# Softmax denominators in the attention block: reciprocals transposed compactly and broadcast through DRAM, with new layouts, buffers and schedule slots

A Trainium2 kernel in raw Bass, reviewed for correctness before it was run.

## The reference

~~~python
import numpy as np
import jax
import jax.numpy as jnp
def _softmax(x, axis=-1):
    return jax.nn.softmax(x, axis=axis)
def _gelu(x):
    return jax.nn.gelu(x, approximate=True)
def _silu(x):
    return jax.nn.silu(x)
def _sigmoid(x):
    return jax.nn.sigmoid(x)
def _layernorm(x, axis=-1, eps=1e-05):
    m = jnp.mean(x, axis=axis, keepdims=True)
    v = jnp.var(x, axis=axis, keepdims=True)
    return (x - m) / jnp.sqrt(v + eps)
def _scatter_add(tgt, idx, src, axis=0):
    return tgt.at[idx].add(src)
def _segment_sum(src, seg, n):
    return jax.ops.segment_sum(src, seg, n)
kernel_name = 'mk_prb_d1_jaxref_r8_336b27'
def setup_inputs(seed: int=0):
    np.random.seed(seed)
    _w = jnp.asarray
    def _L0_attn_setup():
        import jax, jax.numpy as jnp
        import numpy as np
        EPS = 1e-06
        def _rmsnorm(x, scale):
            var = jnp.mean(jnp.square(x), axis=-1, keepdims=True)
            return x * jax.lax.rsqrt(var + EPS) * scale
        key = jax.random.key(seed)
        ks = jax.random.split(key, 6)
        B, S, D, H, Dh = (2, 256, 128, 16, 64)
        x = jax.random.normal(ks[0], (B, S, D), dtype=jnp.float32)
        norm_scale = jnp.ones((D,), dtype=jnp.float32)
        wq = jax.random.normal(ks[1], (D, H, Dh), dtype=jnp.float32) / np.sqrt(D)
        wk = jax.random.normal(ks[2], (D, H, Dh), dtype=jnp.float32) / np.sqrt(D)
        wv = jax.random.normal(ks[3], (D, H, Dh), dtype=jnp.float32) / np.sqrt(D)
        w_out = jax.random.normal(ks[4], (H, Dh, D), dtype=jnp.float32) / np.sqrt(H * Dh)
        b_out = jnp.zeros((D,), dtype=jnp.float32)
        return {'x': x, 'norm_scale': norm_scale, 'wq': wq, 'wk': wk, 'wv': wv, 'w_out': w_out, 'b_out': b_out}
    _L0_attn_in = _L0_attn_setup()
    def _L0_ffn_setup():
        import jax, jax.numpy as jnp
        import numpy as np
        EMB, HID, E, TOPK = (128, 512, 8, 2)
        key = jax.random.key(seed)
        ks = jax.random.split(key, 10)
        s = 0.02
        return {'x': jax.random.normal(ks[0], (4, 256, EMB), jnp.float32), 'rw1': s * jax.random.normal(ks[1], (EMB, HID), jnp.float32), 'rb1': jnp.zeros((HID,), jnp.float32), 'rw2': s * jax.random.normal(ks[2], (HID, E), jnp.float32), 'rb2': jnp.zeros((E,), jnp.float32), 'w1': s * jax.random.normal(ks[3], (E, EMB, HID), jnp.float32), 'b1': jnp.zeros((E, HID), jnp.float32), 'w2': s * jax.random.normal(ks[4], (E, HID, EMB), jnp.float32), 'b2': jnp.zeros((E, EMB), jnp.float32)}
    _L0_ffn_in = _L0_ffn_setup()
    _d = {'L0_attn_x': _L0_attn_in['x'], 'L0_attn_norm_scale': _L0_attn_in['norm_scale'], 'L0_attn_wq': _L0_attn_in['wq'], 'L0_attn_wk': _L0_attn_in['wk'], 'L0_attn_wv': _L0_attn_in['wv'], 'L0_attn_w_out': _L0_attn_in['w_out'], 'L0_attn_b_out': _L0_attn_in['b_out'], 'L0_ffn_rw1': _L0_ffn_in['rw1'], 'L0_ffn_rb1': _L0_ffn_in['rb1'], 'L0_ffn_rw2': _L0_ffn_in['rw2'], 'L0_ffn_rb2': _L0_ffn_in['rb2'], 'L0_ffn_w1': _L0_ffn_in['w1'], 'L0_ffn_b1': _L0_ffn_in['b1'], 'L0_ffn_w2': _L0_ffn_in['w2'], 'L0_ffn_b2': _L0_ffn_in['b2']}
    _x0 = _d['L0_attn_x']
    _d['L0_attn_x'] = jax.random.normal(jax.random.fold_in(jax.random.key(seed), 1), (16, 512, 128), dtype=_x0.dtype)
    del _x0
    return _d
def reference(L0_attn_x, L0_attn_norm_scale, L0_attn_wq, L0_attn_wk, L0_attn_wv, L0_attn_w_out, L0_attn_b_out, L0_ffn_rw1, L0_ffn_rb1, L0_ffn_rw2, L0_ffn_rb2, L0_ffn_w1, L0_ffn_b1, L0_ffn_w2, L0_ffn_b2):
    def _L0_attn_ref(x, norm_scale, wq, wk, wv, w_out, b_out):
        import jax, jax.numpy as jnp
        import numpy as np
        EPS = 1e-06
        def _rmsnorm(x, scale):
            var = jnp.mean(jnp.square(x), axis=-1, keepdims=True)
            return x * jax.lax.rsqrt(var + EPS) * scale
        dtype = x.dtype
        softmax_dtype = jnp.float32
        h = _rmsnorm(x, norm_scale)
        q = jnp.einsum('bsd,dhe->bshe', h, wq)
        k = jnp.einsum('bsd,dhe->bshe', h, wk)
        v = jnp.einsum('bsd,dhe->bshe', h, wv)
        head_dim = q.shape[-1]
        scale = head_dim ** (-0.5)
        q = (q * scale).astype(softmax_dtype)
        kf = k.astype(softmax_dtype)
        weights = jnp.einsum('bqhd,bkhd->bhqk', q, kf)
        weights = jax.nn.softmax(weights, axis=-1).astype(dtype)
        new_vals = jnp.einsum('bhqk,bkhd->bqhd', weights, v).astype(dtype)
        out = jnp.einsum('bqhe,hed->bqd', new_vals, w_out) + b_out
        return out
    def _L0_ffn_ref(x, rw1, rb1, rw2, rb2, w1, b1, w2, b2):
        import jax, jax.numpy as jnp
        import numpy as np
        EMB, HID, E, TOPK = (128, 512, 8, 2)
        B, S, D = x.shape
        logits = jax.nn.silu(jnp.einsum('bsd,dh->bsh', x, rw1) + rb1)
        logits = jnp.einsum('bsh,he->bse', logits, rw2) + rb2
        k_logits, k_index = jax.lax.top_k(logits, TOPK)
        k_prob = jax.nn.softmax(k_logits, axis=-1)
        xf = x.reshape(B * S, D)
        k_index_f = k_index.reshape(B * S, TOPK)
        k_prob_f = k_prob.reshape(B * S, TOPK)
        out = jnp.zeros_like(xf)
        for e in range(E):
            we = jnp.sum(jnp.where(k_index_f == e, k_prob_f, 0.0), axis=-1)
            h = jax.nn.silu(xf @ w1[e] + b1[e]) @ w2[e] + b2[e]
            out = out + we[:, None] * h
        return out.reshape(B, S, D)
    x = L0_attn_x
    xn = _layernorm(x, axis=-1)
    x = x + _L0_attn_ref(xn, L0_attn_norm_scale, L0_attn_wq, L0_attn_wk, L0_attn_wv, L0_attn_w_out, L0_attn_b_out) + _L0_ffn_ref(xn, L0_ffn_rw1, L0_ffn_rb1, L0_ffn_rw2, L0_ffn_rb2, L0_ffn_w1, L0_ffn_b1, L0_ffn_w2, L0_ffn_b2)
    return x
_drawn_inputs = setup_inputs
def setup_inputs(seed=0):
    import zlib
    import numpy as np
    out = dict(_drawn_inputs(seed))
    spreads = {'L0_attn_norm_scale': (1.0, 0.2),
     'L0_attn_b_out': (0.0, 0.1),
     'L0_ffn_rb1': (0.0, 0.277),
     'L0_ffn_rb2': (0.0, 0.1),
     'L0_ffn_b1': (0.0, 0.46),
     'L0_ffn_b2': (0.0, 0.1)}
    factors = {}
    for name, (base, spread) in spreads.items():
        noise = np.random.default_rng([zlib.crc32(name.encode()), seed]).standard_normal(out[name].shape)
        drawn = base * np.exp(spread * noise) if base else spread * noise
        out[name] = jnp.asarray(drawn.astype(out[name].dtype))
    for name, factor in factors.items():
        out[name] = (out[name] * factor).astype(out[name].dtype)
    return out
~~~

## The kernel before

This version passed the check below.

~~~python
from contextlib import ExitStack
import numpy as np
import concourse.bass as bass
from concourse import mybir
F32 = mybir.dt.float32
F32R = mybir.dt.float32r
ALU = mybir.AluOpType
ACT = mybir.ActivationFunctionType
AX = mybir.AxisListType
P = 128
D = 128
S = 512
H = 16
DH = 64
HP = H // 2
QT = S // P
E = 8
HID = 512
NC = HID // P
SLOTS = H * QT
LAG = 6
NP = 8
NX = 2
BIG = 1.0e30
FILL = [1, 3, 4, 5, 7, 8, 10, 11]
LEAD = 3
VALUES = [5, 7, 9, 11]
WEIGH = [8, 10, 13, 16, 20, 24, 28]
class Queues:
    def __init__(self):
        self.items = {"pe": [], "dve": [], "act": [], "pool": [], "sp": []}
        self.count = {}
        self.value = {}
    def add(self, engine, make, needs=(), name=None, step=1, sem=None):
        key = None
        if name is not None:
            key = sem or (engine + "_" + name[0])
            self.count[key] = self.count.get(key, 0) + step
            self.value[name] = (key, self.count[key])
        self.items[engine].append((make, [self.value[n] for n in needs if n is not None], key, step))
    def emit(self, engine, eng, sems):
        seen = {}
        for make, needs, key, step in self.items[engine]:
            for sem, value in needs:
                if seen.get(sem, 0) < value:
                    eng.wait_ge(sems[sem], value)
                    seen[sem] = value
            ins = make(eng)
            if key is not None:
                ins.then_inc(sems[key], step)
def block_kernel(nc, x, wq, wk, wv, wout, ns, bout, rw1, rb1, rw2, rb2, w1, b1, w2, b2, ident, lower, pick, out):
    NB = x.shape[0] // S
    q = Queues()
    with ExitStack() as ctx:
        def sb(name, shape, dt=F32):
            return ctx.enter_context(nc.sbuf_tensor(name, shape, dt))
        xin = sb("xin", [P, NX, QT, D])
        idn = sb("idn", [P, P])
        low = sb("low", [P, E * E])
        WQ = [sb("WQhi", [P, H * DH], F32R), sb("WQlo", [P, H * DH], F32R)]
        WK = [sb("WKhi", [P, H * DH], F32R), sb("WKlo", [P, H * DH], F32R)]
        WV = [sb("WVhi", [P, H * DH], F32R), sb("WVlo", [P, H * DH], F32R)]
        R1 = [sb("R1hi", [P, HID], F32R), sb("R1lo", [P, HID], F32R)]
        W1 = [sb("W1hi", [P, E * HID], F32R), sb("W1lo", [P, E * HID], F32R)]
        W2 = sb("W2hi", [P, E * NC * D], F32R)
        W2L = sb("W2lo", [P, 2, NC * D], F32R)
        WO = sb("WO", [P, HP, D])
        R2 = sb("R2", [P, NC, 32])
        RB2 = sb("RB2", [P, 1])
        PICK = sb("PICK", [P, E])
        RB1 = sb("RB1", [P, NC])
        B1 = sb("B1", [P, E * NC])
        NS = sb("NS", [P, 1])
        BB = sb("BB", [E, D])
        BO = sb("BO", [P, 1])
        bn = sb("bn", [P, QT, 6])
        mv = sb("mv", [P, QT, 2])
        lnt = sb("lnt", [P, 4, QT])
        sqi = sb("sqi", [P, 2 * QT])
        sqo = sb("sqo", [P, 2 * QT])
        XT = [sb("XThi", [P, S], F32R), sb("XTlo", [P, S], F32R)]
        HT = [sb("HThi", [P, S], F32R), sb("HTlo", [P, S], F32R)]
        V = sb("V", [P, QT, H * DH])
        QS = sb("QS", [P, 4, S], F32R)
        KS = sb("KS", [P, 4, 2, S], F32R)
        PR = sb("PR", [P, NP, S])
        rows = PR[:, 0:2].rearrange("p k (t d) -> p k t d", t=QT)
        C1 = PR[:, 2, 0:QT * E * E].rearrange("p (t a b) -> p t a b", t=QT, a=E)
        C2 = PR[:, 2, QT * E * E:2 * QT * E * E].rearrange("p (t a b) -> p t a b", t=QT, a=E)
        LG4 = PR[:, 3, :]
        NM = sb("NM", [P, 8])
        junk = sb("junk", [1, 4])
        RS = sb("RS", [P, 2, QT, H])
        RI = sb("RI", [P, 2, QT, 2])
        RX = sb("RX", [P, QT, P])
        RB = sb("RB", [P, S])
        PT = sb("PT", [P, 4, QT, S])
        OT = sb("OT", [P, HP, S])
        HS = PT[:, 0:2].rearrange("p a b s -> p (a b) s")
        WEB = PT[:, 2:4].rearrange("p a b s -> p (a b) s")
        HH = [(QS[:, 2, :], QS[:, 3, :]), (KS[:, 2, 0, :], KS[:, 2, 1, :]), (KS[:, 3, 0, :], KS[:, 3, 1, :])]
        LG = sb("LG", [P, QT, E])
        gt = PR[:, 3, 0:8 * QT * E].rearrange("p (k t e) -> p k t e", k=8, t=QT)
        gm = sb("gm", [P, 2, QT])
        WE = sb("WE", [P, 2, QT, E])
        WET = RB[0:E, :]
        acc = RX
        whole = acc[:].rearrange("p t d -> p (t d)")
        w2_lo = nc.dram_tensor("w2_lo", (E, P, NC * D), F32, kind="Internal").ap()
        we_rows = nc.dram_tensor("we_rows", (E, S), F32, kind="Internal").ap()
        bank = [ctx.enter_context(nc.psum_tensor(f"bank{i}", [P, 512], F32)) for i in range(8)]
        SR, TR, GB, OB, MB = [0, 1, 2], [3, 4], 5, 6, 7
        XR = TR + [OB]
        freed = {}
        turn = {"S": 0, "T": 0, "X": 0}
        def ring(name, banks):
            b = banks[turn[name] % len(banks)]
            turn[name] += 1
            return b
        add = q.add
        xv = x.rearrange("(b t p) d -> b p t d", t=QT, p=P)
        ov = out.rearrange("(b t p) d -> b p t d", t=QT, p=P)
        def load(name, dst, src):
            add("sp", lambda e: e.dma_start(dst, src), name=("load", name), step=16, sem="load_" + name)
        def load_x(b):
            add("sp", lambda e: e.dma_start(xin[:, b % NX], xv[b]),
                needs=[("st", b - NX)] if b >= NX else [],
                name=("x", b), step=16, sem=f"x_{b % NX}")
        wq_s = PT[:, 0, 0:2].rearrange("p a b -> p (a b)")
        wk_s = PT[:, 1, 0:2].rearrange("p a b -> p (a b)")
        wv_s = PT[:, 2, 0:2].rearrange("p a b -> p (a b)")
        r1_s = PT[:, 3, 0]
        def stage(n):
            src = (w1 if n < E else w2)[:, n % E * 512:(n % E + 1) * 512]
            add("sp", lambda e: e.dma_start(OT[:, 4 + n % 4, :], src), needs=[split_name(n - 4)] if n >= 4 else [],
                name=("stage", n), step=16, sem=f"stage_{n % 4}")
        def split_name(n):
            return ("wlo", "w1" if n < E else "w2", n % E)
        load_x(0)
        load("id", idn[:], ident)
        load("ns", NS[:], ns)
        load("wq", wq_s, wq)
        load("wk", wk_s, wk)
        load("wv", wv_s, wv)
        load("r1", r1_s, rw1)
        for n in range(4):
            stage(n)
        if NB > 1:
            load_x(1)
        load("low", low[:], lower)
        load("r2", R2[:].rearrange("p a b -> p (a b)"), rw2)
        load("rb2", RB2[:], rb2)
        load("rb1", RB1[:], rb1)
        load("b1", B1[:], b1)
        load("wo", WO[:].rearrange("p a b -> p (a b)"), wout)
        load("b2", BB[0:E, :], b2)
        load("bo", BO[:], bout)
        load("pick", PICK[:], pick)
        def stats(b, part=None):
            if part is None:
                for k in range(8):
                    stats(b, k)
            elif part == 0:
                for t in range(QT):
                    add("dve", lambda e, t=t: e.bn_stats(bn[:, t, :], xin[:, b % NX, t, :]),
                        needs=[("x", b), ("ln", b - 1, "mv") if b else None], name=("ln", b, "bn"))
            elif part == 1:
                for t in range(QT):
                    add("dve", lambda e, t=t: e.bn_aggr(mv[:, t, :], bn[:, t, :]),
                        needs=[("ln", b, "bn"), ("rows", b - 1) if b else None], name=("ln", b, "mv"))
            elif part == 2:
                add("dve", lambda e: e.tensor_scalar(lnt[:, 0, :], mv[:, :, 1], 1e-5, None, ALU.add),
                    needs=[("ln", b, "mv")], name=("ln", b, "a"))
            elif part == 3:
                add("dve", lambda e: e.reciprocal(sqi[:, 0:QT], lnt[:, 0, :]),
                    needs=[("ln", b, "a"), ("sqrt", b - 1) if b else None], name=("ln", b, "ra"))
            elif part == 4:
                add("dve", lambda e: e.tensor_tensor(lnt[:, 1, :], mv[:, :, 1], sqi[:, 0:QT], ALU.mult),
                    needs=[("ln", b, "ra")], name=("ln", b, "ms"))
            elif part == 5:
                add("dve", lambda e: e.tensor_scalar(lnt[:, 2, :], lnt[:, 1, :], 1e-6, None, ALU.add),
                    needs=[("ln", b, "ms")], name=("ln", b, "mse"))
            elif part == 6:
                add("dve", lambda e: e.reciprocal(lnt[:, 3, :], lnt[:, 2, :]),
                    needs=[("ln", b, "mse")], name=("ln", b, "rm"))
            else:
                add("dve", lambda e: e.tensor_tensor(sqi[:, QT:2 * QT], lnt[:, 3, :], sqi[:, 0:QT], ALU.mult),
                    needs=[("ln", b, "rm")], name=("ln", b, "rr"))
        def roots(b):
            add("act", lambda e: e.activation(sqo[:], sqi[:], ACT.Sqrt),
                needs=[("ln", b, "rr"), ("rows", b - 1) if b else None], name=("sqrt", b))
        def make_rows(b, ks=(1, 0)):
            for k in ks:
                for t in range(QT):
                    add("dve", lambda e, k=k, t=t: e.tensor_scalar(
                        rows[:, k, t, :], xin[:, b % NX, t, :], mv[:, t, 0:1], sqo[:, k * QT + t:k * QT + t + 1],
                        ALU.subtract, ALU.mult),
                        needs=[("sqrt", b), ("T", b - 1, SLOTS - 1) if b else None],
                        name=("rows", b) if k == 0 else ("hrows", b))
        def turn_rows(b, k):
            bk = GB if k else MB
            for t in range(QT):
                add("pe", lambda e, t=t: e.transpose(bank[bk][:, t * P:(t + 1) * P], rows[:, k, t, :], idn[:]),
                    needs=[("hrows" if k else "rows", b), ("load", "id"), freed.get(bk)], name=("hT" if k else "xT", b))
            T = HT if k else XT
            name = "hTs" if k else "xTs"
            old = None
            if b:
                old = ("S", b - 1, SLOTS - 1) if k else ("w1", b - 1, E * NC - 1)
            if k:
                add("dve", lambda e: e.tensor_scalar(T[0][:], bank[bk][:], NS[:], None, ALU.mult),
                    needs=[("hT", b), old, ("load", "ns")], name=(name, b, 0))
                add("dve", lambda e: e.scalar_tensor_tensor(T[1][:], bank[bk][:], NS[:], T[0][:],
                                                            ALU.mult, ALU.subtract),
                    needs=[(name, b, 0)], name=(name, b, 1))
            else:
                add("dve", lambda e: e.tensor_copy(T[0][:], bank[bk][:]), needs=[("xT", b), old], name=(name, b, 0))
                add("dve", lambda e: e.tensor_tensor(T[1][:], bank[bk][:], T[0][:], ALU.subtract),
                    needs=[(name, b, 0)], name=(name, b, 1))
            freed[bk] = (name, b, 1)
        def three(e, ps, w, m):
            e.matmul(ps, w[1], m[0], start=True, stop=False)
            e.matmul(ps, w[0], m[1], start=False, stop=False)
            return e.matmul(ps, w[0], m[0], start=False, stop=True)
        def halves(T, *idx):
            return [t[idx] for t in T]
        def preload(b, func):
            add("act", lambda e: e.activation(junk[:, 1:2], junk[:, 0:1], func), needs=[("junk",)])
        def split_weights(name, src, T, n, scale=1.0, on="pool"):
            for c in range(n) if isinstance(n, int) else n:
                s = slice(c * 512, (c + 1) * 512)
                add("act", lambda e, s=s: e.mul(T[0][:, s], src[:, s], scale), needs=[("load", name)], name=("whi", name, c))
                if on == "dve":
                    add("dve", lambda e, s=s: e.scalar_tensor_tensor(
                        T[1][:, s], src[:, s], scale, T[0][:, s], ALU.mult, ALU.subtract),
                        needs=[("whi", name, c)], name=("wlo", name, c))
                    continue
                if scale != 1.0:
                    add("pool", lambda e, s=s: e.tensor_scalar(src[:, s], src[:, s], scale, None, ALU.mult),
                        needs=[("whi", name, c)], name=("wsc", name, c))
                add("pool", lambda e, s=s: e.tensor_tensor(T[1][:, s], src[:, s], T[0][:, s], ALU.subtract),
                    needs=[("whi", name, c), ("wsc", name, c) if scale != 1.0 else None], name=("wlo", name, c))
        def split_chunk(n):
            ex = n % E
            s = slice(ex * 512, (ex + 1) * 512)
            src = OT[:, 4 + n % 4, :]
            hi = (W1[0] if n < E else W2)[:, s]
            lo = W1[1][:, s] if n < E else W2L[:, ex % 2, :]
            add("act", lambda e: e.copy(hi, src), needs=[("stage", n)], name=("whi",) + split_name(n)[1:])
            add("pool", lambda e: e.tensor_tensor(lo, src, hi, ALU.subtract),
                needs=[("whi",) + split_name(n)[1:], ("w2st", ex - 2) if n >= E + 2 else None], name=split_name(n))
            if n >= E:
                add("sp", lambda e: e.dma_start(w2_lo[ex], W2L[:, ex % 2, :].bitcast(F32)),
                    needs=[split_name(n)], name=("w2st", ex), step=16, sem=f"w2st_{ex % 2}")
            if n + 4 < 2 * E:
                stage(n + 4)
        def load_low(m):
            if m < NB * E:
                add("sp", lambda e: e.dma_start(W2L[:, m % 2, :].bitcast(F32), w2_lo[m % E]),
                    needs=[("w2st", E - 2), ("w2st", E - 1), ("w2", (m - 2) // E, (m - 2) % E) if m >= 2 else None],
                    name=("w2lo", m), step=16, sem=f"w2lo_{m % 2}")
        add("dve", lambda e: e.memset(junk[:], 0.5), name=("junk",))
        preload(0, ACT.Sqrt)
        stats(0)
        roots(0)
        make_rows(0, (1,))
        split_weights("wk", wk_s, WK, [0], on="dve")
        split_weights("wq", wq_s, WQ, [0], DH ** -0.5, on="dve")
        turn_rows(0, 1)
        def values(b, ts=range(QT)):
            for t in ts:
                for f in range(2):
                    bk = ring("S", SR)
                    add("pe", lambda e, t=t, f=f, bk=bk: three(
                        e, bank[bk][:], halves(HT, slice(None), slice(t * P, (t + 1) * P)),
                        halves(WV, slice(None), slice(f * 512, (f + 1) * 512))),
                        needs=[("hTs", b, 1), ("wlo", "wv", f), freed.get(bk)], name=("V", b, t, f))
                    eng = "act" if f else "dve"
                    copy = (lambda e, o, i: e.copy(o, i)) if f else (lambda e, o, i: e.tensor_copy(o, i))
                    add(eng, lambda e, t=t, f=f, bk=bk, copy=copy: copy(e, V[:, t, f * 512:(f + 1) * 512], bank[bk][:]),
                        needs=[("V", b, t, f), ("PV", b - 1, HP - 1) if b else None], name=("Vs", f, b, t))
                    freed[bk] = ("Vs", f, b, t)
        def project_pair(b, p, key):
            W, name = (WK, "k") if key else (WQ, "q")
            pb = GB if key or p else MB
            add("pe", lambda e: three(e, bank[pb][:], halves(W, slice(None), slice(p * P, (p + 1) * P)),
                                      halves(HT, slice(None), slice(None))),
                needs=[("hTs", b, 1), ("wlo", "w" + name, p // 4), freed.get(pb)], name=(name, b, p))
            n = b * HP + p
            old = pair_free(n)
            for j in range(2):
                hi, lo, src, own, other, h = pair_tiles(p, key, j)
                add("act", lambda e, hi=hi, src=src: e.copy(hi, src), needs=[(name, b, p), *old], name=(name + "hi", b, p, j))
        def pair_free(n):
            old = [("S", (n - 2) // HP, (n - 2) % HP * 8 + 7)] if n >= 2 else []
            if n % HP == 1 and n > HP:
                old.append(("w2", n // HP - 1, E - 1))
            return old
        def pair_tiles(p, key, j):
            h = (2 * p + j) % 4
            own, other = slice(j * DH, (j + 1) * DH), slice((1 - j) * DH, (2 - j) * DH)
            hi = KS[own, h, 0, :] if key else QS[own, h, :]
            lo = KS[own, h, 1, :] if key else QS[other, h, :]
            return hi, lo, bank[GB if key or p else MB][own, :], own, other, h
        def low_pair(b, p, key):
            name = "k" if key else "q"
            n = b * HP + p
            old = pair_free(n)
            for j in range(2):
                hi, lo, src, own, other, h = pair_tiles(p, key, j)
                add("dve", lambda e, hi=hi, lo=lo, src=src: e.tensor_tensor(lo, src, hi, ALU.subtract),
                    needs=[(name + "hi", b, p, j), *old], name=(name + "lo", b, p, j))
                if key:
                    add("sp", lambda e, h=h, own=own, other=other: e.dma_start(
                        KS[other, h].bitcast(F32), KS[own, h].bitcast(F32)),
                        needs=[(name + "lo", b, p, j), *old], name=("kdup", b, p, j), step=16, sem=f"kdup_{h}")
            freed[GB if key or p else MB] = (name + "lo", b, p, 1)
        def scores(b, i):
            h, t = divmod(i, QT)
            n = b * SLOTS + i
            p, j = divmod(h, 2)
            bk = ring("S", SR)
            def make(e):
                e.matmul(bank[bk][:], QS[:, h % 4, t * P:(t + 1) * P], KS[:, h % 4, 1, :], start=True, stop=False)
                return e.matmul(bank[bk][:], QS[:, h % 4, t * P:(t + 1) * P], KS[:, h % 4, 0, :], start=False, stop=True)
            add("pe", make, needs=[("qlo", b, p, j), ("klo", b, p, j), ("kdup", b, p, j), freed.get(bk)], name=("S", b, i))
            add("dve", lambda e: e.tensor_reduce(NM[:, n % 8:n % 8 + 1], bank[bk][:], AX.X, ALU.max, negate=True),
                needs=[("S", b, i), ("exp", (n - 8) // SLOTS, (n - 8) % SLOTS) if n >= 8 else None],
                name=("max", b, i))
            freed[bk] = ("exp", b, i)
            return bk
        def probs(b, i, bk):
            h, t = divmod(i, QT)
            n = b * SLOTS + i
            need = [("max", b, i)]
            if n >= NP:
                need.append(("T", (n - NP) // SLOTS, (n - NP) % SLOTS))
            if b >= 2:
                need.append(("ri", b - 2, h // 2))
            if b and i == 2:
                need.append(("gate", b - 1, 5))
            if b and i == 3:
                need.append(("gate", b - 1, 16))
            if i < 2:
                need.append(("xT", b))
            add("act", lambda e: e.activation(PR[:, n % NP, :], bank[bk][:], ACT.Exp, bias=NM[:, n % 8:n % 8 + 1],
                                              accum_out=RS[:, b % 2, t, h:h + 1]),
                needs=need, name=("exp", b, i))
        def turn_probs(b, i):
            h, t = divmod(i, QT)
            n = b * SLOTS + i
            bk = ring("T", TR)
            def make(e):
                for j in range(QT):
                    m = e.transpose(bank[bk][:, j * P:(j + 1) * P], PR[:, n % NP, j * P:(j + 1) * P], idn[:])
                return m
            add("pe", make, needs=[("exp", b, i), freed.get(bk)], name=("T", b, i))
            old = []
            m = b * H + h - 4
            if m >= 0:
                old = [("PV", m // H, m % H // 2)]
            if b and h < 2:
                old = [lo_name(b - 1, E * NC - 1), lo_name(b - 1, E * NC - 2), ("lg", b - 1)]
            if b and h in (2, 3):
                old = [("acc", b - 1, E - 1)]
            if b == 0 and h < 4:
                old = [("wlo",) + (("wq", 1), ("wk", 1), ("wv", 1), ("r1", 0))[h]]
            dst = PT[:, h % 4, :, t * P:(t + 1) * P]
            src = bank[bk][:].rearrange("p (j q) -> p j q", j=QT)
            if i % 2:
                add("act", lambda e: e.copy(dst, src), needs=[("T", b, i), *old], name=("PTa", b, h, t))
                freed[bk] = ("PTa", b, h, t)
            else:
                add("dve", lambda e: e.tensor_copy(dst, src), needs=[("T", b, i), *old], name=("PTd", b, h, t))
                freed[bk] = ("PTd", b, h, t)
        def pv(b, p, k):
            def make(e):
                for j in range(2):
                    h = 2 * p + j
                    m = e.matmul(bank[OB][j * DH:(j + 1) * DH, :], V[:, k, h * DH:(h + 1) * DH], PT[:, h % 4, k, :],
                                 start=(k == 0), stop=(k == QT - 1))
                return m
            needs = []
            if k == 0:
                h = 2 * p + 1
                needs = [("PTd", b, h, 2), ("PTa", b, h, 3), ("Vs", 0, b, QT - 1), ("Vs", 1, b, QT - 1), freed.get(OB)]
            add("pe", make, needs=needs, name=("PV", b, p) if k == QT - 1 else None)
        def denominators(b, p):
            n = b * HP + p
            add("dve", lambda e: e.reciprocal(RI[:, n % 2], RS[:, b % 2, :, 2 * p:2 * p + 2]),
                needs=[("exp", b, 8 * p + 7), ("rx", (n - 2) // HP, (n - 2) % HP) if n >= 2 else None],
                name=("ri", b, p))
            add("pool", lambda e: e.tensor_copy(
                RX[:].rearrange("p t (h e) -> p (t h) e", h=2),
                RI[:, n % 2].rearrange("p t h -> p (t h)").unsqueeze(2).to_broadcast([P, 2 * QT, DH])),
                needs=[("ri", b, p), ("R", (n - 1) // HP, (n - 1) % HP) if n else None,
                       ("oT", b - 1) if b and p == 0 else None], name=("rx", b, p))
        def spread(b, p):
            n = b * HP + p
            def make(e):
                for t in range(QT):
                    m = e.transpose(bank[MB][:, t * P:(t + 1) * P], RX[:, t, :], idn[:])
                return m
            prev = [("OT", (n - 1) // HP, (n - 1) % HP)] if n else []
            if b and p == 0:
                prev.append(("b2", b - 1))
                prev.append(("wrow", b - 1))
            add("pe", make, needs=[("rx", b, p), freed.get(MB)], name=("R", b, p))
            add("act", lambda e: e.copy(RB[:], bank[MB][:]), needs=[("R", b, p), *prev], name=("RB", b, p))
            freed[MB] = ("RB", b, p)
        def heads_out(b, p):
            add("dve", lambda e: e.tensor_tensor(OT[:, p, :], bank[OB][:], RB[:], ALU.mult),
                needs=[("PV", b, p), ("RB", b, p), ("OP", b - 1) if b else None,
                       split_name(8 + p) if b == 0 and p >= 4 else None], name=("OT", b, p))
            freed[OB] = ("OT", b, p)
        def attention(b):
            for i in range(SLOTS + LAG + 10):
                if i < SLOTS:
                    if i % 8 == 0 and i // 8 + 1 < HP:
                        project_pair(b, i // 8 + 1, True)
                    if i % 8 == 1 and i // 8 + 1 < HP:
                        low_pair(b, i // 8 + 1, True)
                    if i % 8 == 6 and i // 8 + 1 < HP:
                        low_pair(b, i // 8 + 1, False)
                    if i % 8 == 5 and i // 8 + 1 < HP:
                        project_pair(b, i // 8 + 1, False)
                    bk = scores(b, i)
                if b and i in FILL:
                    project(b - 1, FILL.index(i))
                if b and i == 14:
                    finish(b - 1)
                if b == 0 and i in (2, 5, 8, 11):
                    values(b, (i // 3,))
                if 0 <= i - LAG < SLOTS:
                    turn_probs(b, i - LAG)
                if i < SLOTS:
                    probs(b, i, bk)
                j = i - LAG - 9
                if j >= 0 and j % 2 == 0:
                    p, k = divmod(j // 2, 4)
                    if p < HP:
                        pv(b, p, k)
                        if k == 0:
                            denominators(b, p)
                        if k == 2:
                            spread(b, p)
                        if k == 3:
                            heads_out(b, p)
                if 26 <= i < 26 + 4 * 8 and i % 4 == 2 and b + 1 < NB:
                    stats(b + 1, (i - 26) // 4)
                if i == SLOTS and b + 1 < NB:
                    roots(b + 1)
                if i == SLOTS + 3:
                    preload(b, ACT.Silu)
                if b == 0 and i >= 2 and (i - 2) % 3 == 0 and (i - 2) // 3 < 2 * E:
                    split_chunk((i - 2) // 3)
                if b == 0 and i in (50, 51):
                    load_low(i - 50)
                if 0 <= i - SLOTS - LAG < len(tail):
                    tail[i - SLOTS - LAG](b)
        hcount = [0]
        hfree = {}
        on_pool = lambda n: n < 8 or n % 4 == 1
        def lo_name(b, n):
            return ("hloP" if on_pool(n) else "hloD", b, n)
        def hidden(b, T, off, bias, k, name, wlo):
            bk = ring("S", SR)
            add("pe", lambda e: three(e, bank[bk][:], halves(T, slice(None), slice(off, off + P)),
                                      halves(XT, slice(None), slice(None))),
                needs=[("xTs", b, 1), wlo, freed.get(bk)], name=(name, b, k))
            s = hcount[0] % 8
            hcount[0] += 1
            add("act", lambda e: e.activation(HS[:, s, :], bank[bk][:], ACT.Silu, bias=bias),
                needs=[(name, b, k), ("load", "rb1"), ("load", "b1"), hfree.get(s), ("PV", b, HP - 2)],
                name=(name + "s", b, k))
            freed[bk] = (name + "s", b, k)
            return s
        def router(b):
            return [hidden(b, R1, c * P, RB1[:, c:c + 1], c, "r1", ("wlo", "r1", 0)) for c in range(NC)]
        def expert_in(b, n):
            if n < E * NC:
                state["h", n] = hidden(b, W1, n * P, B1[:, n:n + 1], n, "w1", ("wlo", "w1", n // NC))
        def expert_halves(b, n):
            if n >= E * NC:
                return
            s = state["h", n]
            m = b * E * NC + n
            hi, lo = HH[m % 3]
            old = ("w2c", (m - 3) // (E * NC), (m - 3) % (E * NC)) if n >= 3 else ("S", b, SLOTS - 1)
            add("act", lambda e: e.copy(hi, HS[:, s, :]), needs=[("w1s", b, n), old], name=("hhi", b, n))
            add("pool" if on_pool(n) else "dve", lambda e: e.tensor_tensor(lo, HS[:, s, :], hi, ALU.subtract),
                needs=[("hhi", b, n), old], name=lo_name(b, n))
            hfree[s] = lo_name(b, n)
        def logits(b, hs):
            def make(e):
                for c in range(NC):
                    m = e.matmul(bank[MB][32 * c:32 * c + 32, :], R2[:, c, :], HS[:, hs[c], :], start=True, stop=True,
                                 tile_position=(0, 32 * c))
                return m
            add("pe", make, needs=[("r1s", b, NC - 1), ("load", "r2"), freed.get(MB)], name=("lg", b))
            for s in hs:
                hfree[s] = ("lg", b)
            add("dve", lambda e: e.tensor_scalar(LG4, bank[MB][:], RB2[:], None, ALU.add),
                needs=[("lg", b), ("load", "rb2"), ("T", b, SLOTS - 1)], name=("lgs", b))
            freed[MB] = ("lgs", b)
        def turn_logits(b):
            def make(e):
                for t in range(QT):
                    m = e.matmul(bank[MB][:, t * E:(t + 1) * E], LG4[:, t * P:(t + 1) * P], PICK[:], start=True, stop=True)
                return m
            add("pe", make, needs=[("lgs", b), ("load", "pick"), freed.get(MB)], name=("lgT", b))
        def gates(b):
            last = [("lgT", b)]
            def step(k, make, *more):
                add("dve", make, needs=[*last, *more], name=("gate", b, k))
                last[0] = ("gate", b, k)
            every = [P, QT, E, E]
            l1 = LG[:].unsqueeze(2).to_broadcast(every)
            l2 = LG[:].unsqueeze(3).to_broadcast(every)
            lw = low[:].rearrange("p (a b) -> p a b", a=E).unsqueeze(1).to_broadcast(every)
            step(0, lambda e: e.tensor_copy(LG[:], bank[MB][:, 0:QT * E].rearrange("p (t e) -> p t e", t=QT)))
            freed[MB] = ("gate", b, 0)
            step(1, lambda e: e.tensor_tensor(C1, l1, l2, ALU.is_ge), ("T", b, SLOTS - 1))
            step(2, lambda e: e.tensor_tensor(C2, l1, l2, ALU.is_gt))
            step(3, lambda e: e.tensor_tensor(C1, C1, lw, ALU.mult), ("load", "low"))
            step(4, lambda e: e.tensor_tensor(C1, C1, C2, ALU.max))
            step(5, lambda e: e.tensor_reduce(gt[:, 0], C1, AX.X, ALU.add))
            step(6, lambda e: e.tensor_scalar(gt[:, 1], gt[:, 0], 2.0, None, ALU.is_lt))
            step(7, lambda e: e.tensor_scalar(gt[:, 2], gt[:, 1], -BIG, BIG, ALU.mult, ALU.add))
            step(8, lambda e: e.tensor_tensor(gt[:, 3], gt[:, 1], LG[:], ALU.mult))
            step(9, lambda e: e.tensor_tensor(gt[:, 3], gt[:, 3], gt[:, 2], ALU.add))
            step(10, lambda e: e.tensor_reduce(gm[:, 0], LG[:], AX.X, ALU.max))
            step(11, lambda e: e.tensor_reduce(gm[:, 1], gt[:, 3], AX.X, ALU.min))
            m0 = gm[:, 0].unsqueeze(2).to_broadcast([P, QT, E])
            m1 = gm[:, 1].unsqueeze(2).to_broadcast([P, QT, E])
            step(12, lambda e: e.tensor_tensor(gt[:, 4], LG[:], m1, ALU.subtract))
            step(13, lambda e: e.tensor_tensor(gt[:, 5], LG[:], m0, ALU.subtract))
            step(14, lambda e: e.tensor_tensor(gt[:, 6], gt[:, 4], gt[:, 5], ALU.add))
        def gates_end(b):
            add("act", lambda e: e.activation(gt[:, 7], gt[:, 6], ACT.Tanh, scale=0.5),
                needs=[("gate", b, 14)], name=("tanh", b))
            add("dve", lambda e: e.tensor_scalar(gt[:, 0], gt[:, 7], 0.5, 0.5, ALU.mult, ALU.add),
                needs=[("tanh", b)], name=("gate", b, 15))
            add("dve", lambda e: e.tensor_tensor(WE[:, b % 2], gt[:, 0], gt[:, 1], ALU.mult),
                needs=[("gate", b, 15)], name=("gate", b, 16))
        def turn_gates(b):
            def make(e):
                for t in range(QT):
                    m = e.transpose(bank[MB][0:E, t * P:(t + 1) * P], WE[:, b % 2, t, :], idn[:])
                return m
            add("pe", make, needs=[("gate", b, 16), freed.get(MB)], name=("gT", b))
            add("dve", lambda e: e.tensor_copy(WET, bank[MB][0:E, :]),
                needs=[("gT", b), ("OT", b, HP - 1)], name=("gTs", b))
            freed[MB] = ("gTs", b)
            add("sp", lambda e: e.dma_start(we_rows, WET),
                needs=[("gTs", b), *[("web", b - 1, ex) for ex in range(E) if b]], name=("wrow", b), step=16, sem="wrow")
            for ex in range(E):
                add("sp", lambda e, ex=ex: e.dma_start(WEB[:, ex, :], we_rows[ex:ex + 1, :].to_broadcast([P, S])),
                    needs=[("wrow", b), ("PV", b, HP - 1)], name=("web", b, ex), step=16, sem=f"web_{ex}")
        obk = {}
        def expert_out(b, n):
            ex, c = divmod(n, NC)
            m = b * E + ex
            if c == 0:
                obk[0] = ring("X", XR)
            bk = obk[0]
            hi, lo = HH[(b * E * NC + n) % 3]
            wh, wl = W2[:, n * D:(n + 1) * D], W2L[:, m % 2, c * D:(c + 1) * D]
            def make(e):
                e.matmul(bank[bk][:], wh, hi, start=(c == 0), stop=False)
                e.matmul(bank[bk][:], wl, hi, start=False, stop=False)
                return e.matmul(bank[bk][:], wh, lo, start=False, stop=(c == NC - 1))
            add("pe", make, needs=[lo_name(b, n), ("w2lo", m), ("whi", "w2", E - 1), freed.get(bk) if c == 0 else None],
                name=("w2c", b, n))
            if c < NC - 1:
                return
            obk[ex + 1] = bk
            q.value[("w2", b, ex)] = q.value[("w2c", b, n)]
            load_low(m + 2)
        def weigh(b, ex, bk):
            dst = whole if ex == 0 else WEB[:, ex, :]
            add("dve", lambda e: e.tensor_tensor(dst, bank[bk][:], WEB[:, ex, :], ALU.mult),
                needs=[("w2", b, ex), ("web", b, ex), ("R", b, HP - 1)], name=("wy", b, ex))
            freed[bk] = ("wy", b, ex)
            if ex:
                add("pool", lambda e: e.tensor_tensor(whole, whole, WEB[:, ex, :], ALU.add),
                    needs=[("wy", b, ex), ("wy", b, 0), ("acc", b, ex - 1) if ex > 1 else None], name=("acc", b, ex))
        def gate_bias(b):
            add("pe", lambda e: e.matmul(bank[OB][:], BB[:], WET, start=True, stop=False),
                needs=[("OT", b, HP - 1), ("gTs", b), ("load", "b2"), freed.get(OB)], name=("b2", b))
        def project(b, p):
            add("pe", lambda e: e.matmul(bank[OB][:], WO[:, p, :], OT[:, p, :], start=False, stop=(p == HP - 1)),
                needs=[("OT", b, HP - 1), ("load", "wo")], name=("OP", b))
            if p == HP - 1:
                add("dve", lambda e: e.scalar_tensor_tensor(whole, bank[OB][:], BO[:], whole, ALU.add, ALU.add),
                    needs=[("OP", b), ("acc", b, E - 1), ("load", "bo")], name=("part", b))
                freed[OB] = ("part", b)
        def finish(b):
            def make(e):
                for t in range(QT):
                    m = e.transpose(bank[MB][:, t * P:(t + 1) * P], acc[:, t, :], idn[:])
                return m
            add("pe", make, needs=[("part", b), freed.get(MB)], name=("oT", b))
            rows_ = xin[:, b % NX].rearrange("p t d -> p (t d)")
            add("dve", lambda e: e.tensor_tensor(rows_, bank[MB][:], rows_, ALU.add),
                needs=[("oT", b), ("x", b)], name=("sum", b))
            freed[MB] = ("sum", b)
            add("sp", lambda e: e.dma_start(ov[b], xin[:, b % NX]), needs=[("sum", b)], name=("st", b), step=16, sem="st")
            if b + NX < NB:
                load_x(b + NX)
        state = {}
        tail = [
            lambda b: state.__setitem__("r", router(b)),
            lambda b: [f(b, n) for n in range(LEAD) for f in (expert_in, expert_halves)],
            lambda b: make_rows(b + 1, (1,)) if b + 1 < NB else None,
            lambda b: logits(b, state["r"]),
        ]
        def feed_forward(b):
            more = b + 1 < NB
            for n in range(E * NC):
                ex, c = divmod(n, NC)
                expert_in(b, n + LEAD)
                if n == 0:
                    turn_logits(b)
                    gates(b)
                if n == E * NC - NC:
                    preload(b, ACT.Exp)
                    if more:
                        turn_rows(b + 1, 0)
                if n == 3:
                    gates_end(b)
                if n == 5:
                    turn_gates(b)
                expert_out(b, n)
                expert_halves(b, n + LEAD)
                if n in WEIGH:
                    ex = WEIGH.index(n)
                    weigh(b, ex, obk[ex + 1])
                if n == 5 and more:
                    make_rows(b + 1, (0,))
                if n == 3 and more:
                    turn_rows(b + 1, 1)
                if n in VALUES and more:
                    values(b + 1, (VALUES.index(n),))
                if n == 24 and more:
                    project_pair(b + 1, 0, True)
                    low_pair(b + 1, 0, True)
                if n == 26 and more:
                    project_pair(b + 1, 0, False)
                    low_pair(b + 1, 0, False)
            weigh(b, E - 1, obk[E])
            gate_bias(b)
        project_pair(0, 0, True)
        low_pair(0, 0, True)
        project_pair(0, 0, False)
        low_pair(0, 0, False)
        preload(0, ACT.Exp)
        make_rows(0, (0,))
        split_weights("wv", wv_s, WV, 2)
        split_weights("wk", wk_s, WK, [1])
        split_weights("wq", wq_s, WQ, [1], DH ** -0.5)
        split_weights("r1", r1_s, R1, 1)
        turn_rows(0, 0)
        for b in range(NB):
            attention(b)
            feed_forward(b)
        for p in range(HP):
            project(NB - 1, p)
        finish(NB - 1)
        sems = {k: ctx.enter_context(nc.semaphore("s_" + k)) for k in q.count}
        block = ctx.enter_context(nc.Block())
        @block.sync
        def _(eng):
            q.emit("sp", eng, sems)
            for k, v in q.count.items():
                if k in ("st", "wrow") or k.startswith("w2st"):
                    eng.wait_ge(sems[k], v)
        @block.tensor
        def _(eng):
            q.emit("pe", eng, sems)
        @block.vector
        def _(eng):
            q.emit("dve", eng, sems)
        @block.scalar
        def _(eng):
            q.emit("act", eng, sems)
        @block.gpsimd
        def _(eng):
            q.emit("pool", eng, sems)
def arrange(a):
    f = np.ascontiguousarray
    x = a["L0_attn_x"]
    return {
        "x": f(x.reshape(-1, D)),
        "wq": f(a["L0_attn_wq"].reshape(D, H * DH)),
        "wk": f(a["L0_attn_wk"].reshape(D, H * DH)),
        "wv": f(a["L0_attn_wv"].reshape(D, H * DH)),
        "wout": f(a["L0_attn_w_out"].reshape(HP, P, D).transpose(1, 0, 2).reshape(P, HP * D)),
        "ns": f(a["L0_attn_norm_scale"].reshape(D, 1)),
        "bout": f(a["L0_attn_b_out"].reshape(D, 1)),
        "rw1": f(a["L0_ffn_rw1"]),
        "rb1": f(a["L0_ffn_rb1"].reshape(NC, P).T),
        "rw2": f(np.pad(a["L0_ffn_rw2"].reshape(NC, P, E).transpose(1, 0, 2), ((0, 0), (0, 0), (0, 32 - E))).reshape(P, NC * 32)),
        "rb2": f(np.pad(a["L0_ffn_rb2"].reshape(E, 1), ((0, P - E), (0, 0)))),
        "w1": f(a["L0_ffn_w1"].transpose(1, 0, 2).reshape(D, E * HID)),
        "b1": f(a["L0_ffn_b1"].reshape(E * NC, P).T),
        "w2": f(a["L0_ffn_w2"].reshape(E, NC, P, D).transpose(2, 0, 1, 3).reshape(P, E * NC * D)),
        "b2": f(a["L0_ffn_b2"]),
        "ident": np.eye(P, dtype=np.float32),
        "lower": np.tile(np.tril(np.ones((E, E), np.float32), -1).reshape(1, E * E), (P, 1)),
        "pick": np.tile(np.eye(32, E, dtype=np.float32), (4, 1)),
    }
def kernel(**inputs):
    import concourse.bacc as _bacc
    from concourse.bass_utils import run_bass_kernel_spmd as _run
    shape = inputs["L0_attn_x"].shape
    arrays = arrange({k: np.asarray(v) for k, v in inputs.items()})
    nc = _bacc.Bacc("TRN2", target_bir_lowering=False, num_devices=1)
    args = [nc.dram_tensor(f"in_{n}", v.shape, F32, kind="ExternalInput").ap() for n, v in arrays.items()]
    args.append(nc.dram_tensor("out_0", (shape[0] * shape[1], D), F32, kind="ExternalOutput").ap())
    block_kernel(nc, *args)
    r = _run(nc, [{f"in_{n}": v for n, v in arrays.items()}], core_ids=[0])
    return np.asarray(r.results[0]["out_0"]).reshape(shape)
~~~

## The change

The change takes the widening of the softmax reciprocals away from the Pool, Tensor and Scalar engines. Each head pair's reciprocals are now transposed once as a [128, 8] block, copied to a small row tile, stored to DRAM, and broadcast by DMA into `RB`, 64 partitions per head. `RS` and `RI` become head-major so that the rows arrive in query order, and `acc` gets its own buffer because `RX` is gone. `denominators` runs two slots before the pair's first value product, and `spread` runs at that product, so the DMA round trip is hidden.

~~~diff
--- before.py
+++ after.py
@@ -89,11 +89,11 @@
         C2 = PR[:, 2, QT * E * E:2 * QT * E * E].rearrange("p (t a b) -> p t a b", t=QT, a=E)
         LG4 = PR[:, 3, :]
         NM = sb("NM", [P, 8])
         junk = sb("junk", [1, 4])
-        RS = sb("RS", [P, 2, QT, H])
-        RI = sb("RI", [P, 2, QT, 2])
-        RX = sb("RX", [P, QT, P])
+        RS = sb("RS", [P, 2, H, QT])
+        RI = sb("RI", [P, 2, 2, QT])
+        RT = sb("RT", [2 * QT, P])
         RB = sb("RB", [P, S])
         PT = sb("PT", [P, 4, QT, S])
         OT = sb("OT", [P, HP, S])
         HS = PT[:, 0:2].rearrange("p a b s -> p (a b) s")
@@ -103,11 +103,12 @@
         gt = PR[:, 3, 0:8 * QT * E].rearrange("p (k t e) -> p k t e", k=8, t=QT)
         gm = sb("gm", [P, 2, QT])
         WE = sb("WE", [P, 2, QT, E])
         WET = RB[0:E, :]
-        acc = RX
+        acc = sb("acc", [P, QT, D])
         whole = acc[:].rearrange("p t d -> p (t d)")
         w2_lo = nc.dram_tensor("w2_lo", (E, P, NC * D), F32, kind="Internal").ap()
+        l_rows = nc.dram_tensor("l_rows", (2 * QT, P), F32, kind="Internal").ap()
         we_rows = nc.dram_tensor("we_rows", (E, S), F32, kind="Internal").ap()
         bank = [ctx.enter_context(nc.psum_tensor(f"bank{i}", [P, 512], F32)) for i in range(8)]
         SR, TR, GB, OB, MB = [0, 1, 2], [3, 4], 5, 6, 7
         XR = TR + [OB]
@@ -343,9 +344,9 @@
                 need.append(("gate", b - 1, 16))
             if i < 2:
                 need.append(("xT", b))
             add("act", lambda e: e.activation(PR[:, n % NP, :], bank[bk][:], ACT.Exp, bias=NM[:, n % 8:n % 8 + 1],
-                                              accum_out=RS[:, b % 2, t, h:h + 1]),
+                                              accum_out=RS[:, b % 2, h, t:t + 1]),
                 needs=need, name=("exp", b, i))
         def turn_probs(b, i):
             h, t = divmod(i, QT)
             n = b * SLOTS + i
@@ -386,29 +387,28 @@
                 needs = [("PTd", b, h, 2), ("PTa", b, h, 3), ("Vs", 0, b, QT - 1), ("Vs", 1, b, QT - 1), freed.get(OB)]
             add("pe", make, needs=needs, name=("PV", b, p) if k == QT - 1 else None)
         def denominators(b, p):
             n = b * HP + p
-            add("dve", lambda e: e.reciprocal(RI[:, n % 2], RS[:, b % 2, :, 2 * p:2 * p + 2]),
-                needs=[("exp", b, 8 * p + 7), ("rx", (n - 2) // HP, (n - 2) % HP) if n >= 2 else None],
+            add("dve", lambda e: e.reciprocal(RI[:, n % 2], RS[:, b % 2, 2 * p:2 * p + 2, :]),
+                needs=[("exp", b, 8 * p + 7), ("R", (n - 2) // HP, (n - 2) % HP) if n >= 2 else None],
                 name=("ri", b, p))
-            add("pool", lambda e: e.tensor_copy(
-                RX[:].rearrange("p t (h e) -> p (t h) e", h=2),
-                RI[:, n % 2].rearrange("p t h -> p (t h)").unsqueeze(2).to_broadcast([P, 2 * QT, DH])),
-                needs=[("ri", b, p), ("R", (n - 1) // HP, (n - 1) % HP) if n else None,
-                       ("oT", b - 1) if b and p == 0 else None], name=("rx", b, p))
+            add("pe", lambda e: e.transpose(bank[MB][0:2 * QT, 0:P], RI[:, n % 2].rearrange("p h t -> p (h t)"), idn[:]),
+                needs=[("ri", b, p), freed.get(MB)], name=("R", b, p))
         def spread(b, p):
             n = b * HP + p
-            def make(e):
-                for t in range(QT):
-                    m = e.transpose(bank[MB][:, t * P:(t + 1) * P], RX[:, t, :], idn[:])
-                return m
+            add("dve", lambda e: e.tensor_copy(RT[:], bank[MB][0:2 * QT, 0:P]),
+                needs=[("R", b, p), ("rrow", (n - 1) // HP, (n - 1) % HP) if n else None], name=("rt", b, p))
+            freed[MB] = ("rt", b, p)
+            add("sp", lambda e: e.dma_start(l_rows, RT[:]),
+                needs=[("rt", b, p), ("RB", (n - 1) // HP, (n - 1) % HP) if n else None],
+                name=("rrow", b, p), step=16, sem="rrow")
             prev = [("OT", (n - 1) // HP, (n - 1) % HP)] if n else []
             if b and p == 0:
                 prev.append(("b2", b - 1))
                 prev.append(("wrow", b - 1))
-            add("pe", make, needs=[("rx", b, p), freed.get(MB)], name=("R", b, p))
-            add("act", lambda e: e.copy(RB[:], bank[MB][:]), needs=[("R", b, p), *prev], name=("RB", b, p))
-            freed[MB] = ("RB", b, p)
+            add("sp", lambda e: e.dma_start(RB[:], l_rows.rearrange("(h t) q -> h (t q)", h=2).unsqueeze(1)
+                                            .to_broadcast([2, DH, S])),
+                needs=[("rrow", b, p), *prev], name=("RB", b, p), step=16, sem="RB")
         def heads_out(b, p):
             add("dve", lambda e: e.tensor_tensor(OT[:, p, :], bank[OB][:], RB[:], ALU.mult),
                 needs=[("PV", b, p), ("RB", b, p), ("OP", b - 1) if b else None,
                        split_name(8 + p) if b == 0 and p >= 4 else None], name=("OT", b, p))
@@ -440,13 +440,13 @@
                     p, k = divmod(j // 2, 4)
                     if p < HP:
                         pv(b, p, k)
                         if k == 0:
-                            denominators(b, p)
-                        if k == 2:
                             spread(b, p)
                         if k == 3:
                             heads_out(b, p)
+                if j >= -2 and j % 8 == 6 and (j + 2) // 8 < HP:
+                    denominators(b, (j + 2) // 8)
                 if 26 <= i < 26 + 4 * 8 and i % 4 == 2 and b + 1 < NB:
                     stats(b + 1, (i - 26) // 4)
                 if i == SLOTS and b + 1 < NB:
                     roots(b + 1)
@@ -579,9 +579,9 @@
             load_low(m + 2)
         def weigh(b, ex, bk):
             dst = whole if ex == 0 else WEB[:, ex, :]
             add("dve", lambda e: e.tensor_tensor(dst, bank[bk][:], WEB[:, ex, :], ALU.mult),
-                needs=[("w2", b, ex), ("web", b, ex), ("R", b, HP - 1)], name=("wy", b, ex))
+                needs=[("w2", b, ex), ("web", b, ex), ("oT", b - 1) if b and ex == 0 else None], name=("wy", b, ex))
             freed[bk] = ("wy", b, ex)
             if ex:
                 add("pool", lambda e: e.tensor_tensor(whole, whole, WEB[:, ex, :], ALU.add),
                     needs=[("wy", b, ex), ("wy", b, 0), ("acc", b, ex - 1) if ex > 1 else None], name=("acc", b, ex))
@@ -672,9 +672,9 @@
         @block.sync
         def _(eng):
             q.emit("sp", eng, sems)
             for k, v in q.count.items():
-                if k in ("st", "wrow") or k.startswith("w2st"):
+                if k in ("st", "wrow", "rrow") or k.startswith("w2st"):
                     eng.wait_ge(sems[k], v)
         @block.tensor
         def _(eng):
             q.emit("pe", eng, sems)
~~~

## The check

The check is the build for the chip, then a run in the instruction-level simulator with its race detector on. The run must end, and the outputs must be finite and agree with the reference within bounds. The ways it can end:

A. it passes
B. a data race: two accesses to the same memory (SBUF, PSUM or DRAM) that nothing orders, a PSUM bank conflict among them
C. a semaphore race: a wait that different increments can meet, or an increment or clear that is not ordered with a wait and can change what the wait sees
D. deadlock or hang: instructions wait on each other for ever, whether the build finds the cycle, the simulator stops, or the run times out
E. NaN or inf turns up in an output or on the way
F. wrong values: finite, but they differ from the reference by more than the check allows
G. a read of memory that was never written or still holds another tile's data, or an access out of bounds
H. the build refuses the kernel: no space, an operand or instruction that the hardware rules do not allow, or a check of the builder such as low-precision accumulation
I. the chip stops the program with an error

## The review, before the run

**PSUM bank `MB` between `R` and `rt` (least trusted).** The old `spread` queued the transpose, the evacuation and the `freed[MB]` update together. Now `denominators` writes `bank[MB][0:2 * QT, 0:P]` and leaves `freed[MB]` unchanged. The reader `rt` and `freed[MB] = ("rt", b, p)` come later, in `spread`. Any user of `MB` queued between the two sees an old release.

With `j = i - LAG - 9 = i - 15`:
- `denominators(b, 0)` fires at j = -2, since -2 % 8 is 6 in Python. That is i = 13.
- `spread(b, 0)` fires at j = 0, which is i = 15.
- `if b and i == 14: finish(b - 1)` falls between them.

`finish` transposes four blocks of `acc` over all of `bank[MB]`. It waits on `("part", b-1)` and on `freed.get(MB)`, which is still `("xTs", b, 1)`, the release `R` itself used. Nothing makes it wait for `rt`.

The resulting order for every b >= 1:
- PE: `R(b,0)`, then `oT(b-1)`.
- DVE: `sum(b-1)`, which waits for `oT`, then `rt(b,0)`.

`rt` therefore always copies `bank[MB][0:8, 0:128]` after `oT` has replaced it. `RT` holds tokens 0–7 by 128 dims of the previous batch's `acc`, not reciprocals. `RB` broadcasts these values and `OT[:, 0, :]` for heads 0 and 1 is scaled by them. NB is 8192 / 512 = 16, so 15 of the 16 batches are wrong.

The values stay finite: unnormalised sums times ordinary outputs. The error is far above rounding.

This need not be a race. The two writes are both on PE, and the Trainium skill's TensorE page says matmuls complete in program order. DVE has already waited for `oT` when `rt` runs, and the next `MB` write, `R(b,1)`, waits for `rt(b,0)`.

Other pairs are safe. For p >= 1 the window is i = 8p+13 to 8p+15, with no `MB` user inside. Pair 7 covers 69 to 71, and `logits` comes at 73. Batch 0 has no `finish`.

**`RI`, `RS`.** `ri(n)` waits for `R(n-2)`, matching the two slots. `exp` for b >= 2 still waits for `ri(b-2)`. Safe.

**`RT`, `l_rows`.** `rt(n)` waits for `rrow(n-1)`; `rrow(n)` waits for `rt(n)` and `RB(n-1)`; `RB(n)` waits for `rrow(n)`. Safe.

**`RB`.** It waits for `OT(n-1)` and, at p = 0, for `b2` and `wrow` of the last batch, which read `WET`. `gTs` waits for `OT(b, HP-1)`. Safe.

**Semaphore counts.** `rrow` and `RB` step by 16 with one DMA in flight each: `rt(n)` gates on `rrow(n-1)`, and `RB(n)` follows `OT(n-1)`, which waited for `RB(n-1)`. SP waits for `rrow` at the end. Safe.

**Deadlock.** Every need names an instruction queued earlier and every engine runs in order, so no cycle can form. All new names exist when looked up; `exp(b, 8p+7)` is queued at i = 8p+7, before 8p+13.

**`acc`.** `wy(b,0)` now waits for `oT(b-1)`, the last reader. Safe.

**Layout.** Transposed row 4h+t holds query tile t of head h. `"(h t) q -> h (t q)"` gives partition 64h+e, column 128t+q, which matches `OB`. Correct where the data survives.

**Build.** The [128, 8] fp32 transpose matches the existing gate transpose. The broadcast DMA pairs a [2, 64, 512] source with a [128, 512] destination: equal element counts, unequal shapes, a small refusal risk. SBUF totals about 212,684 bytes per partition before padding. The Trainium skill's SBUF page gives about 208 KiB usable (212,992), so the fit is very tight.

Chances: A 4, B 8, C 1, D 1, E 2, F 74, G 1, H 9, I 0.
Forecast: F.

## The result

The version gave wrong values.

~~~text
output 0 (16, 512, 128): relative error 1.865e+01 (under 2e-2 is asked for); farthest at (11, 343, 24): 447.87969970703125 for -1.5884331464767456
~~~

## The repair

A later version passed the same check. Against the failing version:

~~~diff
--- before.py
+++ after.py
@@ -391,6 +391,8 @@
             add("dve", lambda e: e.reciprocal(RI[:, n % 2], RS[:, b % 2, 2 * p:2 * p + 2, :]),
                 needs=[("exp", b, 8 * p + 7), ("R", (n - 2) // HP, (n - 2) % HP) if n >= 2 else None],
                 name=("ri", b, p))
+        def turn_denominators(b, p):
+            n = b * HP + p
             add("pe", lambda e: e.transpose(bank[MB][0:2 * QT, 0:P], RI[:, n % 2].rearrange("p h t -> p (h t)"), idn[:]),
                 needs=[("ri", b, p), freed.get(MB)], name=("R", b, p))
         def spread(b, p):
@@ -427,7 +429,7 @@
                     bk = scores(b, i)
                 if b and i in FILL:
                     project(b - 1, FILL.index(i))
-                if b and i == 14:
+                if b and i == 13:
                     finish(b - 1)
                 if b == 0 and i in (2, 5, 8, 11):
                     values(b, (i // 3,))
@@ -444,8 +446,10 @@
                             spread(b, p)
                         if k == 3:
                             heads_out(b, p)
+                if j >= -4 and j % 8 == 4 and (j + 4) // 8 < HP:
+                    denominators(b, (j + 4) // 8)
                 if j >= -2 and j % 8 == 6 and (j + 2) // 8 < HP:
-                    denominators(b, (j + 2) // 8)
+                    turn_denominators(b, (j + 2) // 8)
                 if 26 <= i < 26 + 4 * 8 and i % 4 == 2 and b + 1 < NB:
                     stats(b + 1, (i - 26) // 4)
                 if i == SLOTS and b + 1 < NB:
~~~

## Which parts matter

Each of these was run through the same check:

- only the part of the repair at lines 430 to 430 (from `if b and i == 14:`) of the failing version: passed the check

## Why

**The fault.** A read and a write of PSUM bank `MB` were moved apart in the queueing order, and another user of the bank was queued between them.

`denominators` now queues the transpose `R` into `bank[MB][0:2 * QT, 0:P]`, but leaves `freed[MB]` as it was. The reader, `rt`, and the line `freed[MB] = ("rt", b, p)` come later, in `spread`. In the passing version `spread` queued transpose, copy and release together.

With `j = i - LAG - 9 = i - 15`:
- `denominators(b, 0)` is called at j = -2, which is i = 13.
- `if b and i == 14:` calls `finish(b - 1)`.
- `spread(b, 0)` is called at j = 0, which is i = 15.

`finish` transposes `acc` over all four blocks of `bank[MB]`. Its guard `freed.get(MB)` still gives `("xTs", b, 1)`, set by `turn_rows` late in the previous feed-forward. That is the release `R(b,0)` itself used, so nothing makes `oT` wait for `rt`.

For every b >= 1, PE runs `R(b,0)` and then `oT(b-1)`. DVE runs `sum(b-1)`, which waits for `oT`, and only then `rt(b,0)`. So `RT` receives rows 0–7, columns 0–127 of the transposed `acc` of the previous batch. Through `l_rows` and `RB`, these numbers scale heads 0 and 1 in place of the reciprocals.

The accesses are ordered, only in the wrong order, so the outcome is wrong values and not a race; the run showed them finite. The tool reports no race, and its farthest element, `(11, 343, 24)`, lies in batch 11, one of the affected fifteen.

There is also feedback. `part` adds the attention output to `whole` before `finish` transposes it, so from batch 2 on the false scales come from an already wrong batch.

**The repair.** The line that decides is `if b and i == 13:`. That change alone was run and passed. In the loop body `finish` stands before the call that queues `R`. At i = 13 the order is therefore `oT(b-1)`, `sum(b-1)`, `R(b,0)`. `finish` has set `freed[MB] = ("sum", b - 1)`, so `R` waits until the bank has been read. `rt` is then the next user of the bank, and later users wait for `rt`.

The move does not come too early: the last `project` that queues `part` is at i = 11, the end of `FILL`. This cures the fault and does not merely silence the check.

The split into `denominators` and `turn_denominators`, and the new call at `j % 8 == 4`, queue the reciprocal two slots earlier. They leave `R` at i = 13 and have no part in the cure. Alone they would leave `finish` inside the window (not run).

**Not settled.** `R` still leaves `freed[MB]` stale until `spread`; the repair keeps other users out of the window instead of closing it. No run shows how the error grows from batch to batch, or how much of 447.88 is due to the feedback.

## On a chip

It would do harm on a chip: the program itself queues the overwriting transposes before the copy, so heads 0 and 1 of every batch but the first would be scaled by wrong numbers, and since the accesses are ordered no bank collision would report it. This rests on the code's own queue order and waits; it was not run on a chip.

## The review in hindsight

The review named the cause and the right letter. The deciding step was to turn the call conditions into loop trips: "j = -2, since -2 % 8 is 6 in Python. That is i = 13", then `finish` at 14 and `spread` at 15. It also checked which release `finish` would wait for and found `("xTs", b, 1)`. The third step separated F from B: PE's order places `oT` after `R`, and DVE has waited for `oT` before `rt` runs.

One step was weaker. "The values stay finite: unnormalised sums times ordinary outputs" takes the previous batch's `acc` as ordinary. `project` adds the previous attention output to `whole` before `finish`, so from batch 2 on the scales come from corrupted values. The run reported a finite wrong value, but the growth was not examined.

The doubts about the build did not come true. The broadcast into `RB` and the tight SBUF total both stand unchanged in the version that passed with only the `finish` line moved.

## What to carry to other kernels

When a change splits a routine that wrote a PSUM bank, read it and recorded its release, list every other user of that bank whose queueing falls between the new halves. Compute the trip of each call, negative offsets included, and ask what the recorded release holds at that trip. A writer that takes an old release in that window, with no other wait on the reader, can overwrite the bank before it is read, and if the engines' own order separates the accesses, a race detector may report nothing and only the values show it.
